# A change to a kernel

A Trainium2 kernel in raw Bass. Each change is traced through the code before it is run; then its result is given, and at the end why.

## The inputs

From the reference program:

~~~python
kernel_name = 'mk_conv_preact_d4_conv_nchw64_r2_ab813c'
~~~

The reference program's inputs, by name, type and shape:

~~~text
x: float32 [16, 32, 32, 32]
L0_conv_codebooks: float32 [8, 512, 32]
L1_conv_w_hidden: float32 [192, 32]
L1_conv_b_hidden: float32 [192]
L1_conv_w_dw: float32 [192, 3, 3]
L1_conv_b_dw: float32 [192]
L1_conv_w_proj: float32 [32, 64]
L1_conv_b_proj: float32 [32]
L1_conv_ln_w: float32 [64]
L1_conv_ln_b: float32 [64]
L2_conv_w_ud: float32 [32, 32, 9]
L2_conv_b_ud: float32 [32]
L2_conv_w_du: float32 [32, 32, 9]
L2_conv_b_du: float32 [32]
L2_conv_w_lr: float32 [32, 32, 9]
L2_conv_b_lr: float32 [32]
L2_conv_w_rl: float32 [32, 32, 9]
L2_conv_b_rl: float32 [32]
L3_conv_w_off: float32 [18, 32, 3, 3]
L3_conv_b_off: float32 [18]
L3_conv_g_gn_off: float32 [18]
L3_conv_b_gn_off: float32 [18]
L3_conv_w_dsc: float32 [32, 32, 9, 1]
L3_conv_b_dsc: float32 [32]
L3_conv_g_gn: float32 [32]
L3_conv_b_gn: float32 [32]
~~~

## The kernel

This version passes the check below. Parts that the changes do not touch are left out, as marked.

~~~python
from contextlib import ExitStack
import concourse.bass as bass
from concourse import mybir
F32 = mybir.dt.float32
BF16 = mybir.dt.bfloat16
F16 = mybir.dt.float16
U32 = mybir.dt.uint32
ALU = mybir.AluOpType
ACT = mybir.ActivationFunctionType
AX_X = mybir.AxisListType.X
P = 128
B, C, H, W = 16, 32, 32, 32
G = P // C
J = B // G
HW = H * W
BANK = 512
EPS = 1e-5
START = 1
NC, K = 8, 512
HALF = HW // 2
# ... lines 21 to 24 left out
UNITS = 2 * J
ALL = UNITS * NC
# ... lines 27 to 34 left out
FIRST_CONSTS = ("part_mask", "eps")
FAR = ("pool", "act", "act", "act")
KEPT = 4
# ... lines 38 to 45 stand in the diff
        def t(name, shape, dt=F32):
            return ctx.enter_context(nc.sbuf_tensor("l0_" + name, shape, dt))
        semaphores = []
        def sem(name):
            semaphores.append(ctx.enter_context(nc.semaphore("l0_" + name)))
            return semaphores[-1]
        res = t("res", [P, UNITS, HALF])
        stats = t("stats", [P, J, 2, 6])
        mv = t("mv", [P, J, 2])
        std = t("std", [P, J])
        rstd = t("rstd", [P, J])
# ... lines 57 to 96 left out
        s_gn = [sem("gn_first"), sem("gn_rest")]
        s_std = sem("std")
# ... lines 99 to 117 left out
        s_signed = sem("signed")
        s_last = sem("last_onehots")
# ... lines 120 to 125 stand in the diff
            if isinstance(v, int) and not 0 <= v < ALL:
                return None
            return v, (i - n) % UNITS, par if i >= n else 1 - par
        def periods(period, drain):
            for w in range(ALL):
                stage, i = divmod(w, UNITS)
                period(w, i, True, stage % 2, (stage + 1) // 2 if stage else None)
            for i in range(drain):
                period(ALL + i, i, False, 0, None)
        block = ctx.enter_context(nc.Block())
        @block.sync
        def _(sp):
            def load_x(j):
                for g in range(G):
                    sp.dma_start(X[C * g:C * g + C, j * HW:(j + 1) * HW],
                                 io["x"][J * g + j].rearrange("c h w -> c (h w)")).then_inc(s_x[j], 16)
# ... lines 142 to 273 left out
        def _(act):
# ... lines 275 to 286 left out
            nc.scalar.copy(row_slot[:, 0, :], pick_csq[:, 0, :]).then_inc(s_row, 1)
            nc.scalar.copy(stage_row[:], pick_csq[:]).then_inc(s_row, 1)
            act.wait_ge(s_first, START + 16 * (1 + len(FIRST_CONSTS)))
            def deviation(n, js):
                act.wait_ge(s_gn[n], START + 3 * len(js))
                nc.scalar.activation(std[:, js.start:js.stop], mv[:, js.start:js.stop, 1], ACT.Sqrt,
                                     bias=eps[:]).then_inc(s_std, 1)
            deviation(0, range(1))
            def distance(v, i, n):
                g = FARS["act"][n]
                nc.scalar.activation(away[:, n, :], ib16[:, i % 2, g, :], ACT.Abs,
                                     bias=minus_iota[:, 1:2]).then_inc(s_away, 1)
            def far(v, i, n):
                act.wait_ge(s_away, START + v * len(FARS["act"]) + (n + 1))
                nc.scalar.activation(onehot[:, i % 2, FARS["act"][n], 1, :], away[:, n, :], ACT.Relu,
# ... lines 302 to 307 stand in the diff
                        act.wait_ge(s_score, START + w * TILES + END[k])
                        nc.scalar.activation(gain[:, at:at + GROUPS[k], :], ps[:, at:at + GROUPS[k], PAIRED:],
                                             ACT.Relu).then_inc(s_gain, 1)
                    if isinstance(w, int) and w == 0 and k == 3:
                        deviation(1, range(1, J))
                        act.wait_ge(s_in, START + 16 * (len(CONSTS) - len(FIRST_CONSTS)))
                    if k == 1 and mid:
                        v, vi, vp = mid
                        act.wait_ge(s_steps, START + v + 1)
                        if not isinstance(v, int) or v >= KEPT:
                            act.wait_ge(s_signed, START + v - (KEPT - 1))
                        nc.scalar.copy(step[:, vi % KEPT, :], ps[:, PICK, :]).then_inc(s_step, 1)
# ... lines 320 to 327 left out
                    if k == 5 and late:
# ... lines 329 to 332 left out
                        nc.scalar.activation(signed[:], ps[:, PICK, :], ACT.Sign,
                                             bias=const["minus_tiny"][:]).then_inc(s_sign, 1)
# ... lines 335 to 342 left out
        def _(pool):
# ... lines 344 to 347 left out
            nc.gpsimd.tensor_scalar(cb[:, :, 0], cb_left[:, :, 0], 0.5, None, ALU.mult).then_inc(s_cbp, 1)
            nc.gpsimd.tensor_scalar(cb[:, :, 1], cb_left[:, :, 1], -0.5, None, ALU.mult).then_inc(s_cbp, 1)
            count = 4
            left, other = cb, cb_left
            for a in range(PARTS):
# ... lines 353 to 356 left out
                if a + 1 < PARTS:
                    for kind in range(2):
                        pool.wait_ge(s_cbp, START + count)
                        nc.gpsimd.tensor_tensor(other[:, :, kind], left[:, :, kind], cbp[:, :, kind, a],
# ... lines 361 to 366 stand in the diff
                xi = X[:, i * HALF:(i + 1) * HALF]
                nc.gpsimd.tensor_tensor(xi, xi, res[:, i, :], ALU.add).then_inc(s_kept, 1)
            pool.wait_ge(s_ct, START + 16 * G)
            nc.gpsimd.tensor_tensor(ct[:, :, PAIRED:], ct[:, :, PAIRED:], ct[:, :, :PAIRED],
                                    ALU.subtract).then_inc(s_diff, 1)
# ... lines 372 to 414 left out
        def _(dve):
# ... lines 416 to 507 left out
            def settle(v, i):
                dve.wait_ge(s_sign, START + v + 1)
                nc.vector.tensor_tensor(signed[:], signed[:], step[:, i % KEPT, :], ALU.mult).then_inc(s_signed, 1)
                dve.wait_ge(s_signed, START + v + 1)
                nc.vector.tensor_tensor(res[:, i, :], res[:, i, :], signed[:], ALU.subtract).then_inc(s_res, 1)
            def leave(i):
# ... lines 514 to 519 stand in the diff
                early, fresh, mid, done = (back(w, i, par, n) for n in (1, 2, 3, 5))
                if early:
# ... lines 522 to 535 left out
                if mid:
# ... lines 537 to 539 left out
                                            ALU.add).then_inc(s_off, 1)
                    dve.wait_ge(s_off, START + v + 1)
# ... lines 542 to 551 stand in the diff
HID = 6 * C
QC = 2 * C
PADW = W + 2
# ... lines 555 to 557 left out
OUT_BANK = 2
# ... lines 559 to 566 stand in the diff
            return ctx.enter_context(nc.sbuf_tensor("l1_" + name, shape, dt))
        semaphores = []
# ... lines 569 to 579 stand in the diff
        wh, wd, fa, fb, fc, lnw, lnb, wp, bp = (w1[name] for name in L1_WEIGHTS)
        wc = t("wc", [P, 3, HID])
        qkv = t("qkv", [P, G, TOKT, HID])
        qf = t("qf", [PRODS, 2, BANK])
        prod = t("prod", [PRODS, 2, BANK])
        msum = t("msum", [P, TOKT])
        mean = t("mean", [P, TOKT])
        cen = t("cen", [P, TOKT, QC])
        sq = t("sq", [P, TOKT, QC])
        vsum = t("vsum", [P, TOKT])
        pstd = t("pstd", [P, TOKT])
        prstd = t("prstd", [P, TOKT])
# ... lines 592 to 600 stand in the diff
        s_xtd = sem("xtd")
        s_xi = [sem(f"xi{g}") for g in range(G)]
        s_conv = sem("conv")
        s_qkv = sem("qkv")
# ... lines 605 to 608 left out
        s_ln = sem("ln")
        s_sq = sem("sq")
        s_pstd = sem("pstd")
        s_pool = sem("pool")
        s_tr = sem("tr")
# ... lines 614 to 616 left out
        s_out = sem("out")
        LN_STEPS = 7
        ACT_TAPS = 9 - G
# ... lines 620 to 630 stand in the diff
            def inside(g):
                for u in range(2):
                    sp.dma_start(xr[PIX * u + C:PIX * u + REST, g, :], io["l1_inside"][u]).then_inc(s_xi[g], 16)
            def tap(g, n):
                kx, ky = divmod(n, 3)
                rows = slice(C * g, C * g + C)
                if n < 8:
                    sp.dma_start(xi[C * (n % 4):C * (n % 4) + C, n // 4, g, :],
                                 xt[rows, kx, ky, :]).then_inc(s_xi[g], 16)
                else:
                    halves = xt[rows, kx, ky, :].rearrange("p (a u t) -> p u a t", u=2, t=P)
                    for u in range(2):
                        sp.dma_start(xr[PIX * u:PIX * u + C, g, :].rearrange("p (a t) -> p a t", t=P),
# ... lines 644 to 651 stand in the diff
                            sp.wait_ge(s_xtd, START + (n - FIRST_ACT_TAPS) + 1)
                    tap(g, n)
            for j in range(1, J):
                sp.wait_ge(s_xta, START + (j - 1) * ACT_TAPS + ACT_TAPS + FIRST_ACT_TAPS)
                sp.wait_ge(s_xtd, START + (j - 1) * (9 - ACT_TAPS) + (9 - ACT_TAPS) + (9 - FIRST_ACT_TAPS))
                for g in range(G):
                    sp.wait_ge(s_conv, START + (j - 1) * (G * PAIRS) + PAIRS * (g + 1))
# ... lines 659 to 671 stand in the diff
                        pe.wait_ge(s_qkv, START + done - 1 + py % 2)
                    for n in range(2):
                        for u in range(2):
                            at = P * (2 * py + u)
                            pe.matmul(ps[:, CONV_BANKS[py % 2] + u, 0:HID], xi[:, n, g, at:at + P], wc[:, n, :],
                                      start=(n == 0), stop=False)
                for py in (2 * pair, 2 * pair + 1):
                    for u in range(2):
                        rows = slice(PIX * u, PIX * u + REST)
                        mm = pe.matmul(ps[:, CONV_BANKS[py % 2] + u, 0:HID], xr[rows, g, P * py:P * (py + 1)],
                                       wc[rows, 2, :], start=False, stop=True)
                    mm.then_inc(s_conv, 1)
            def dft(g, j, first):
                pe.wait_ge(s_qkv, START + j * (G * PAIRS) + (g + 1) * PAIRS)
                pe.wait_ge(s_prod, START + j * (2 * G) + 2 * g)
                if not first or g >= 1:
                    pe.wait_ge(s_ln, START + j * (G * LN_STEPS) + ((g - 1) * LN_STEPS + 3))
                if g == 2 and not first:
                    pe.wait_ge(s_biased, START + j * 2)
                for m, at in ((fa, 0), (fb, QC)):
                    if at and (not first or g >= 2):
                        pe.wait_ge(s_yt, START + j * G + (g - 1))
                    for h in range(2):
                        rows = slice(PIX * h, PIX * (h + 1))
                        pe.matmul(ps[0:PRODS, 2 + 2 * h + (at > 0), :], m[rows, :],
                                  qkv[rows, g, :, at:at + QC], start=True, stop=True).then_inc(s_dft, 1)
            def inverse(g, j):
                pe.wait_ge(s_prod, START + j * (2 * G) + (2 * g + 2))
                for h in range(2):
                    mm = pe.matmul(ps[PIX * h:PIX * (h + 1), 4, :], fc[:], prod[:, h, :],
                                   start=True, stop=True)
                mm.then_inc(s_inv, 1)
            def turn(g, j, next_dft=True):
                pe.wait_ge(s_pool, START + j * (3 * G) + (3 * G) + (3 * g + 3))
                if next_dft:
                    pe.wait_ge(s_prod, START + j * (2 * G) + 2 * (g + 2))
                for py in range(PAIRS):
                    mm = pe.transpose(ps[:, 5, P * py:P * (py + 1)],
                                      y[3][:, 2 * py:2 * py + 2, :].rearrange("p t c -> p (t c)"), ident[:])
                mm.then_inc(s_tr, 1)
            def project(j):
                pe.wait_ge(s_yt, START + (j + 1) * G)
                for g in range(G):
                    for u in range(2):
                        rows = slice(QC * u, QC * (u + 1))
# ... lines 717 to 721 left out
            for j in range(J):
                for g in range(G):
                    ahead = (g + 1, j) if g + 1 < G else (0, j + 1) if j + 1 < J else None
                    behind = (g - 1, j) if g else (G - 1, j - 1) if j else None
                    dft(g, j, j == 0)
                    if ahead is not None:
                        conv(*ahead, 0)
# ... lines 729 to 731 left out
                    if ahead is not None:
                        conv(*ahead, 1)
# ... lines 734 to 736 left out
            turn(G - 1, J - 1, False)
# ... lines 738 to 753 stand in the diff
                    act.wait_ge(s_pool, START + j * (3 * G) + 3 * (g + 1))
                    at = CONV_BANKS[py % 2]
                    nc.scalar.copy(qkv[:, g, 2 * py:2 * py + 2, :], ps[:, at:at + 2, 0:HID]).then_inc(s_qkv, 1)
            def copy_yt(g, j):
                act.wait_ge(s_tr, START + j * G + (g + 1))
                act.wait_ge(s_proj, START + j)
                nc.scalar.copy(yt[:, g, :], ps[:, 5, :]).then_inc(s_yt, 1)
            def add_bias(j):
                act.wait_ge(s_proj, START + j + 1)
                act.wait_ge(s_out, START + j * PAIRS)
                for u in range(2):
                    nc.scalar.activation(biased[:, u, :], ps[:, OUT_BANK + u, :], ACT.Identity,
                                         bias=bp[:]).then_inc(s_biased, 1)
            copy_qkv(0, 0, (0, 1, 2, 3))
            for j in range(J):
                for g in range(G):
                    ahead = (g + 1, j) if g + 1 < G else (0, j + 1) if j + 1 < J else None
                    behind = (g - 1, j) if g else (G - 1, j - 1) if j else None
                    for h in range(2):
                        act.wait_ge(s_dft, START + j * (4 * G) + (4 * g + h + 1))
                        act.wait_ge(s_prod, START + j * (2 * G) + (max(0, 2 * g - 1 + h) if g else 0))
                        nc.scalar.copy(qf[:, h, :], ps[0:PRODS, 2 + 2 * h, :]).then_inc(s_qf, 1)
                    if ahead is not None:
                        copy_qkv(*ahead, (0, 1))
                    if g == 1 and j:
                        add_bias(j - 1)
                    act.wait_ge(s_ln, START + j * (G * LN_STEPS) + (g * LN_STEPS + 4))
                    nc.scalar.activation(pstd[:], vsum[:], ACT.Sqrt, bias=eps[:],
                                         scale=1.0 / QC).then_inc(s_pstd, 1)
                    if ahead is not None:
                        copy_qkv(*ahead, (2, 3))
                    if behind is not None:
                        copy_yt(*behind)
# ... lines 787 to 806 stand in the diff
                    pool.wait_ge(s_ln, START + j * (G * LN_STEPS) + (g * LN_STEPS + 6))
                    nc.gpsimd.tensor_tensor(y[1][:], y[0][:], lnw[:, None, :].to_broadcast([P, TOKT, QC]),
                                            ALU.mult).then_inc(s_pool, 1)
                    pool.wait_ge(s_ln, START + j * (G * LN_STEPS) + (g * LN_STEPS + 7))
                    pool.wait_ge(s_tr, START + j * G + g)
# ... lines 812 to 841 stand in the diff
                    dve.wait_ge(s_biased, START + j * 2 + (u + 1))
                    src = biased[:, u, :].rearrange("p (a x r c) -> p x a r c", x=2, r=PATCH, c=PATCH)
# ... lines 844 to 851 stand in the diff
                        nc.vector.tensor_tensor(prod[:, h, :], qf[:, h, :], ps[0:PRODS, 3 + 2 * h, :],
                                                ALU.mult).then_inc(s_prod, 1)
                    base = g * LN_STEPS
                    patches = ps[:, 4, :].rearrange("p (t c) -> p t c", c=QC)
                    dve.wait_ge(s_inv, START + j * G + (g + 1))
                    nc.vector.tensor_reduce(msum[:], patches, AX_X, ALU.add).then_inc(s_ln, 1)
                    dve.wait_ge(s_ln, START + j * (G * LN_STEPS) + (base + 1))
                    nc.vector.tensor_scalar(mean[:], msum[:], 1.0 / QC, None, ALU.mult).then_inc(s_ln, 1)
# ... lines 860 to 870 stand in the diff
                    nc.vector.reciprocal(prstd[:], pstd[:]).then_inc(s_ln, 1)
# ... lines 872 to 884 stand in the diff
ROW = BLK + 2
SHIFTS = (-1, 0, 1)
STEPS = H - 1
DIRS = 4
def load_columns(eng, xz, xi, j, groups, at, done):
    flat = xz[:, j].rearrange("p y x -> p (y x)")
    for g in groups:
# ... lines 892 to 899 stand in the diff
        def t(name, shape, dt=F32):
# ... lines 901 to 918 stand in the diff
        s_zero = sem("zero")
# ... lines 920 to 923 left out
        s_out = sem("out")
        s_next = sem("next_stats")
        s_next_std = sem("next_std")
# ... lines 927 to 946 left out
        def leave(copy, e, turn, half, wait):
            wait(s_turned, START + 2 * turn + half + 1)
            for n in ((0, 1) if e == "dve" else (2, 3)):
                src, dst = bank(turn, n, half)
# ... lines 951 to 964 left out
        def _(pool):
            for seq in (rows, columns):
                for edge in (0, ROW - 1):
                    nc.gpsimd.memset(seq[:, :, :, edge:edge + 1], 0.0).then_inc(s_border, 1)
# ... lines 969 to 972 left out
        def _(pe):
            def part(n):
                return slice(C * n, C * n + C)
# ... lines 976 to 985 stand in the diff
                pe.wait_ge(s_left[e], START + 4)
            pe.wait_ge(s_in, START + 32)
            def step(d, i, parity, n):
# ... lines 989 to 994 left out
                for k, shift in enumerate(SHIFTS):
# ... lines 996 to 1013 left out
            for half in range(2):
                for g in range(G):
                    for r in range(G):
                        b = J * g + 2 * half
                        mm = move(2 * r + half, r, g, columns[part(r), :, b:b + 2, 1:1 + BLK].rearrange("p x j y -> p j y x"))
# ... lines 1019 to 1028 stand in the diff
                    leave(nc.scalar.copy, "act", turn, half, act.wait_ge)
            act.wait_ge(s_next, START + 3)
            nc.scalar.activation(xstd[:, 0:1], xmv[:, 0:1, 1], ACT.Sqrt, bias=eps[:]).then_inc(s_next_std, 1)
            act.wait_ge(s_next_xz, START + 1)
            load_columns(act, xz, xi, 0, range(2, G), PIECES[0], s_xi[1])
# ... lines 1034 to 1054 stand in the diff
            def step(d, i, parity, n):
                dve.wait_ge(s_z, START + n + 1)
                z = ps[:, parity, 0:P].rearrange("p (b x) -> p b x", b=B)
                row = line(d, current(d, i))
                nc.vector.scalar_tensor_tensor(out=row, in0=z, scalar=bias[:, d:d + 1], in1=row,
# ... lines 1060 to 1104 left out
TERMS, SUMS, RAMPS, CUMS = 6, 6, 3, 2
# ... lines 1106 to 1122 left out
def block_l3(nc, ps, X, io, const, w3, ahead, s_xi, out):
    START = 0
    eps = const["eps"]
    xz, xi, xstats, xmv, std, rstd = (ahead[name] for name in ("xz", "xi", "xstats", "xmv", "std", "rstd"))
    with ExitStack() as ctx:
        def t(name, shape, dt=F32):
            return ctx.enter_context(nc.sbuf_tensor("l3_" + name, shape, dt))
        def sem(name):
            return ctx.enter_context(nc.semaphore("l3_" + name))
# ... lines 1132 to 1136 left out
        stats = t("stats", [P, 2, 2, 6])
        mv = t("mv", [P, 2, 2])
# ... lines 1139 to 1149 left out
        s_gn = sem("gn")
        s_shift = sem("shift")
        s_std = sem("std")
        s_xz = sem("xz")
        s_xe = sem("xe")
        s_edge = sem("edge")
# ... lines 1156 to 1176 left out
        s_out = sem("out")
# ... lines 1178 to 1322 left out
        def _(act):
# ... lines 1324 to 1327 left out
            def copy_raw(norm, j, h):
# ... lines 1329 to 1337 left out
                nc.scalar.activation(raw[:, norm, HALF * h:HALF * (h + 1)], ps[:, bank, :], ACT.Identity,
                                     bias=cols[:, 3 * norm:3 * norm + 1]).then_inc(s_raw[norm], 1)
            def group_std(norm, j):
                act.wait_ge(s_gavg[norm], START + j * 2 + 2)
                nc.scalar.activation(gstat[:, norm, 2:3], ps[:, SIDE, 1:2], ACT.Sqrt,
                                     bias=eps[:]).then_inc(s_gstd[norm], 1)
# ... lines 1344 to 1440 left out
        def _(pool):
            a, b = MID, MID + W
            def extend(j):
                image = xe[:, j]
# ... lines 1445 to 1495 left out
        def _(dve):
# ... lines 1497 to 1510 left out
            def moments(norm, j, h):
                dve.wait_ge(s_raw[norm], START + j * 2 + (h + 1))
                nc.vector.bn_stats(stats[:, norm, h, :], raw[:, norm, HALF * h:HALF * (h + 1)]).then_inc(s_gs[norm], 1)
                if h == 1:
                    dve.wait_ge(s_gs[norm], START + j * GS + 2)
                    nc.vector.bn_aggr(mv[:, norm, :], stats[:, norm]).then_inc(s_gs[norm], 1)
# ... lines 1517 to 1553 left out
            for p in range(PASSES):
                j, h = divmod(p, 2)
                for n, (k, m) in enumerate(ITEMS):
# ... lines 1557 to 1561 left out
                    for e in range(2):
# ... lines 1563 to 1569 left out
                        dst = grid(term[:, q % TERMS, :])
# ... lines 1571 to 1636 left out
def lay_out(inputs, np):
# ... lines 1638 to 1651 left out
    part, stage = lane % C // NC, lane % NC
# ... lines 1653 to 1657 left out
    wh, wdw = np.asarray(inputs["L1_conv_w_hidden"]), np.asarray(inputs["L1_conv_w_dw"])
# ... lines 1659 to 1718 left out
    at = np.arange(P)
# ... lines 1720 to 1725 left out
def build_program(nc, io, out):
    with ExitStack() as ctx:
        def t(name, shape, dt=F32):
            return ctx.enter_context(nc.sbuf_tensor(name, shape, dt))
# ... lines 1730 to 1746 stand in the diff
    import concourse.bacc as bacc
# ... lines 1748 to 1750 left out
    io = {n: nc.dram_tensor("in_" + n, a.shape, mybir.dt.from_np(a.dtype), kind="ExternalInput").ap()
          for n, a in arrays.items()}
    out = nc.dram_tensor("out", (B, C, H, W), F32, kind="ExternalOutput").ap()
    build_program(nc, io, out)
    r = run_bass_kernel_spmd(nc, [{"in_" + n: a for n, a in arrays.items()}], core_ids=[0])
    return r.results[0]["out"]
~~~

## The check

Each version is built for the chip and then run in the instruction-level simulator with its race detector on. The run must end, and the outputs must be finite and agree with the reference within bounds. A version can fail by a data race, a semaphore race, a deadlock, NaN or inf, wrong values, a read of memory that it has not written, or a refusal by the build. The simulator fills memory that was never written with NaN and refuses most reads of bytes that still belong to an earlier tile. The race detector takes semaphore waits and drains, with what follows from them, as order. Queue order serves between TensorE's matmuls and transposes, except in the row-tile case below; on another engine it does not order a compute instruction's write after an earlier compute instruction's read, whatever the distance. It also counts as data races, when nothing orders them, two engines on one PSUM bank and 32-partition quadrant, reads included; two matmuls from different row tiles of one tiling mode into one bank and quadrant; and two Pool instructions in which different Q7 cores both read or both write the same 16 partitions, the cores being counted from each operand's start partition. A wait on an engine's compute instruction covers its earlier compute instructions. Most reads of SBUF or PSUM bytes last written under another tensor's name are refused, padding included.

## Change 1, to the kernel above

~~~diff
--- before.py
+++ after.py
@@ -38,8 +38,9 @@
 DRAIN = 5
 LATE_HOTS = (G - 2 + G, G - 2 + G + 2 * G)
 LOWEST = -3.0e38
-def block_l0(nc, ps, X, io, const, w1):
+def block_l0(nc, ps, X, io, const, w1, next1):
     START = 0
+    xpad, nstats, nmv, nstd, nrstd = (next1[name] for name in ("xpad", "stats", "mv", "std", "rstd"))
     ident16, iota, eps = const["ident16"], const["iota"], const["eps"]
     minus_iota, one, block_ones = const["minus_iota"], const["one"], const["block_ones"]
     with ExitStack() as ctx:
@@ -120,6 +121,10 @@
         s_out = sem("out")
         s_later = sem("later_weights")
         s_alone = sem("alone")
+        s_next = sem("next_stats")
+        s_next_std = sem("next_std")
+        s_next_x = sem("next_image")
+        s_border = sem("next_border")
         FARS = {e: [g for g in range(G) if FAR[g] == e] for e in sorted(set(FAR))}
         def back(w, i, par, n):
             v = w - n
@@ -302,6 +307,9 @@
                                      bias=one[:], scale=-1.0).then_inc(s_far["act"], 1)
             def period(w, i, scoring, par, use):
                 early, fresh, mid, late = (back(w, i, par, n) for n in (1, 2, 3, 4))
+                if isinstance(w, int) and w == ALL + 2:
+                    act.wait_ge(s_next, START + 3)
+                    nc.scalar.activation(nstd[:, 0:1], nmv[:, 0:1, 1], ACT.Sqrt, bias=eps[:]).then_inc(s_next_std, 1)
                 for k in range(SLOTS):
                     if scoring:
                         at = WIDE * (k % 2)
@@ -361,6 +369,11 @@
                                                 ALU.subtract).then_inc(s_cbp, 1)
                     count += 2
                     left, other = other, left
+            for edge in (0, H + 1):
+                nc.gpsimd.memset(xpad[:, :, edge, :], 0.0).then_inc(s_border, 1)
+            for edge in (0, W + 1):
+                nc.gpsimd.memset(xpad[:, :, 1:H + 1, edge:edge + 1], 0.0).then_inc(s_border, 1)
+            pool.wait_ge(s_border, START + 4)
             pool.wait_ge(s_in, START + 16 * (len(CONSTS) - len(FIRST_CONSTS)))
             for i in range(UNITS):
                 pool.wait_ge(s_res, START + i + 1)
@@ -514,6 +527,19 @@
                 dve.wait_ge(s_res, START + ALL + i + 1)
                 xi = X[:, i * HALF:(i + 1) * HALF]
                 nc.vector.tensor_tensor(xi, xi, res[:, i, :], ALU.subtract).then_inc(s_out, 1)
+            def next_moments():
+                dve.wait_ge(s_out, START + 2)
+                for h in range(2):
+                    nc.vector.bn_stats(nstats[:, 0, h, :], X[:, h * HALF:(h + 1) * HALF]).then_inc(s_next, 1)
+                dve.wait_ge(s_next, START + 2)
+                nc.vector.bn_aggr(nmv[:, 0, :], nstats[:, 0]).then_inc(s_next, 1)
+            def next_image():
+                dve.wait_ge(s_next_std, START + 1)
+                nc.vector.reciprocal(nrstd[:, 0:1], nstd[:, 0:1]).then_inc(s_next, 1)
+                dve.wait_ge(s_next, START + 4)
+                nc.vector.tensor_scalar(xpad[:, 0, 1:H + 1, 1:W + 1],
+                                        X[:, 0:HW].rearrange("p (y x) -> p y x", x=W),
+                                        nmv[:, 0, 0:1], nrstd[:, 0:1], ALU.subtract, ALU.mult).then_inc(s_next_x, 1)
             def drain(w, i, scoring, par, use):
                 if scoring:
                     return period(w, i, scoring, par, use)
@@ -542,10 +568,15 @@
                     dve.wait_ge(s_product, START + v)
                     nc.vector.tensor_tensor(product[:, vi % 2, :], res[:, vi, :], step[:, vi % KEPT, :],
                                             ALU.mult).then_inc(s_product, 1)
+                if i == 1:
+                    next_moments()
+                if i == 2:
+                    next_image()
                 if done:
                     leave(done[1])
             periods(drain, DRAIN)
             dve.wait_ge(s_out, START + UNITS)
+            dve.wait_ge(s_next_x, START + 1)
 PATCH = 8
 PAIRS = H // PATCH
 TOKT = HW // P
@@ -559,8 +590,10 @@
 PIX = PATCH * PATCH
 PRODS = 4 + 4 * (PIX - 4) // 2
 L1_WEIGHTS = ("l1_wh", "l1_wd", "l1_fa", "l1_fb", "l1_fc", "l1_lnw", "l1_lnb", "l1_wp", "l1_bp")
-def block_l1(nc, ps, X, io, const, w1):
+def block_l1(nc, ps, X, io, const, w1, next1, next2):
     START = 0
+    xpad, stats, mv, std, rstd = (next1[name] for name in ("xpad", "stats", "mv", "std", "rstd"))
+    nstats, nmv, nstd, nrstd = (next2[name] for name in ("stats", "mv", "std", "rstd"))
     ident, eps = const["ident"], const["eps"]
     with ExitStack() as ctx:
         def t(name, shape, dt=F32):
@@ -569,11 +602,6 @@
         def sem(name):
             semaphores.append(ctx.enter_context(nc.semaphore("l1_" + name)))
             return semaphores[-1]
-        stats = t("stats", [P, J, 2, 6])
-        mv = t("mv", [P, J, 2])
-        std = t("std", [P, J])
-        rstd = t("rstd", [P, J])
-        xpad = t("xpad", [P, J, H + 2, PADW])
         xt = t("xt", [P, 3, 3, HW])
         xi = t("xi", [P, 2, G, HW])
         xr = t("xr", [PIX + REST, G, HALF])
@@ -592,9 +620,12 @@
         y = [t(f"y{i}", [P, TOKT, QC]) for i in range(4)]
         yt = t("yt", [P, G, BANK])
         biased = t("biased", [P, 2, BANK])
-        s_border = sem("border")
         s_wc = sem("wc")
-        s_gn = [sem("gn_first"), sem("gn_rest")]
+        s_gn = sem("gn_rest")
+        s_direct = {e: sem("direct_" + e) for e in ("act", "dve", "pool")}
+        s_next = sem("next_stats")
+        s_next_std = sem("next_std")
+        s_next_xn = sem("next_xn")
         s_std = sem("std")
         s_xn = sem("xn")
         s_xta = sem("xta")
@@ -620,11 +651,27 @@
         FIRST_ACT_TAPS = 3
         TAP_LOADS = 16 * 10
         INSIDE_LOADS = 16 * 2
+        def loads(g, j):
+            return INSIDE_LOADS + TAP_LOADS * (j + (g > 0))
         def lay_tap(copy, n, j):
             kx, ky = divmod(n, 3)
             image = xpad[:, bass.ds(j, 1), ky:ky + H, kx:kx + W].rearrange("p j y x -> p (j y) x")
             src = image.rearrange("p (a r) (b c) -> p a b r c", r=PATCH, c=PATCH)
             return copy(xt[:, kx, ky, :].rearrange("p (a b r c) -> p a b r c", a=PAIRS, b=PAIRS, r=PATCH), src)
+        DIRECT = {"act": (0, 1, 2), "dve": (3, 4, 5, 6, 8), "pool": (7,)}
+        def direct(copy, e):
+            for n in DIRECT[e]:
+                kx, ky = divmod(n, 3)
+                src = xpad[0:C, 0, ky:ky + H, kx:kx + W].rearrange("p (a r) (b c) -> p a b r c", r=PATCH, c=PATCH)
+                if n < 8:
+                    dst = xi[C * (n % 4):C * (n % 4) + C, n // 4, 0, :]
+                    copy(dst.rearrange("p (a b r c) -> p a b r c", a=PAIRS, b=PAIRS, r=PATCH),
+                         src).then_inc(s_direct[e], 1)
+                else:
+                    for u in range(2):
+                        dst = xr[PIX * u:PIX * u + C, 0, :].rearrange("p (a b r c) -> p a b r c", a=PAIRS, b=PAIRS // 2,
+                                                                      r=PATCH)
+                        copy(dst, src[:, :, 2 * u:2 * u + 2]).then_inc(s_direct[e], 1)
         block = ctx.enter_context(nc.Block())
         @block.sync
         def _(sp):
@@ -644,8 +691,10 @@
                                      halves[:, u]).then_inc(s_xi[g], 16)
             for g in range(G):
                 inside(g)
-                for n in (3, 0, 4, 1, 5, 2, 6, 7, 8) if g == 0 else range(9):
-                    if g == 0:
+                if g == 0:
+                    continue
+                for n in (3, 0, 4, 1, 5, 2, 6, 7, 8) if g == 1 else range(9):
+                    if g == 1:
                         if n < FIRST_ACT_TAPS:
                             sp.wait_ge(s_xta, START + n + 1)
                         else:
@@ -659,13 +708,17 @@
                     for n in range(9):
                         tap(g, n)
             for g in range(G):
-                sp.wait_ge(s_xi[g], START + INSIDE_LOADS + TAP_LOADS * J)
+                sp.wait_ge(s_xi[g], START + loads(g, J - 1))
         @block.tensor
         def _(pe):
             pe.wait_ge(s_wc, START + 1)
             def conv(g, j, pair):
                 if pair == 0:
-                    pe.wait_ge(s_xi[g], START + INSIDE_LOADS + (j + 1) * TAP_LOADS)
+                    pe.wait_ge(s_xi[g], START + loads(g, j))
+                    if g == 0 and j == 0:
+                        pe.wait_ge(s_direct["act"], START + 3)
+                        pe.wait_ge(s_direct["dve"], START + 6)
+                        pe.wait_ge(s_direct["pool"], START + 1)
                 done = (j * G + g) * PAIRS + 2 * pair
                 for py in (2 * pair, 2 * pair + 1):
                     if done:
@@ -738,16 +791,12 @@
             project(J - 1)
         @block.scalar
         def _(act):
-            for i, js in enumerate((range(1), range(1, J))):
-                act.wait_ge(s_gn[i], START + 3 * len(js))
-                nc.scalar.activation(std[:, js.start:js.stop], mv[:, js.start:js.stop, 1], ACT.Sqrt,
-                                     bias=eps[:]).then_inc(s_std, 1)
-                if i == 0:
-                    act.wait_ge(s_xn, START + 1)
-                    act.wait_ge(s_border, START + 4)
-                    for n in range(FIRST_ACT_TAPS):
-                        lay_tap(nc.scalar.copy, n, 0).then_inc(s_xta, 1)
-            act.wait_ge(s_xn, START + J)
+            direct(nc.scalar.copy, "act")
+            for n in range(FIRST_ACT_TAPS):
+                lay_tap(nc.scalar.copy, n, 0).then_inc(s_xta, 1)
+            act.wait_ge(s_gn, START + 3 * (J - 1))
+            nc.scalar.activation(std[:, 1:], mv[:, 1:, 1], ACT.Sqrt, bias=eps[:]).then_inc(s_std, 1)
+            act.wait_ge(s_xn, START + J - 1)
             def copy_qkv(g, j, pairs):
                 for py in pairs:
                     act.wait_ge(s_conv, START + j * (G * PAIRS) + (g * PAIRS + py + 1))
@@ -787,20 +836,23 @@
                     if j + 1 < J:
                         if g == 0:
                             for i in range(G):
-                                act.wait_ge(s_xi[i], START + INSIDE_LOADS + (j + 1) * TAP_LOADS)
+                                act.wait_ge(s_xi[i], START + loads(i, j))
                         for n in range(3 * g, min(3 * g + 3, ACT_TAPS)):
                             lay_tap(nc.scalar.copy, n, j + 1).then_inc(s_xta, 1)
+                    if (g, j) == (2, J - 1):
+                        act.wait_ge(s_next, START + 3 * (J - 1))
+                        nc.scalar.activation(nstd[:, 0:J - 1], nmv[:, 0:J - 1, 1], ACT.Sqrt,
+                                             bias=eps[:]).then_inc(s_next_std, 1)
             copy_yt(G - 1, J - 1)
             add_bias(J - 1)
         @block.gpsimd
         def _(pool):
-            for edge in (0, H + 1):
-                nc.gpsimd.memset(xpad[:, :, edge, :], 0.0).then_inc(s_border, 1)
-            for edge in (0, W + 1):
-                nc.gpsimd.memset(xpad[:, :, 1:H + 1, edge:edge + 1], 0.0).then_inc(s_border, 1)
+            direct(nc.gpsimd.tensor_copy, "pool")
             pool.sem_inc(s_pool, 3 * G)
             for j in range(J):
                 for g in range(G):
+                    if (g, j) == (G - 1, J - 1):
+                        break
                     v = qkv[:, g, :, 2 * QC:3 * QC]
                     pool.wait_ge(s_ln, START + j * (G * LN_STEPS) + (g * LN_STEPS + 3))
                     nc.gpsimd.tensor_tensor(sq[:], cen[:], cen[:], ALU.mult).then_inc(s_pool, 1)
@@ -812,30 +864,26 @@
                     nc.gpsimd.tensor_tensor(y[3][:], y[2][:], v, ALU.mult).then_inc(s_pool, 1)
         @block.vector
         def _(dve):
-            for i, js in enumerate((range(1), range(1, J))):
-                for j in js:
-                    for h in range(2):
-                        at = j * HW + h * HALF
-                        nc.vector.bn_stats(stats[:, j, h, :], X[:, at:at + HALF]).then_inc(s_gn[i], 1)
-                dve.wait_ge(s_gn[i], START + 2 * len(js))
-                for j in js:
-                    nc.vector.bn_aggr(mv[:, j, :], stats[:, j]).then_inc(s_gn[i], 1)
-                dve.wait_ge(s_std, START + i + 1)
-                nc.vector.reciprocal(rstd[:, js.start:js.stop], std[:, js.start:js.stop]).then_inc(s_gn[i], 1)
-                dve.wait_ge(s_gn[i], START + 3 * len(js) + 1)
-                for j in js:
-                    nc.vector.tensor_scalar(xpad[:, j, 1:H + 1, 1:W + 1],
-                                            X[:, j * HW:(j + 1) * HW].rearrange("p (y x) -> p y x", x=W),
-                                            mv[:, j, 0:1], rstd[:, j:j + 1], ALU.subtract,
-                                            ALU.mult).then_inc(s_xn, 1)
-                if i == 0:
-                    dve.wait_ge(s_xn, START + 1)
-                    dve.wait_ge(s_border, START + 4)
-                    for n in range(FIRST_ACT_TAPS, 9):
-                        lay_tap(nc.vector.tensor_copy, n, 0).then_inc(s_xtd, 1)
-                    nc.vector.tensor_tensor(wc[:], wd[:], wh[:],
-                                            ALU.mult).then_inc(s_wc, 1)
-            dve.wait_ge(s_xn, START + J)
+            direct(nc.vector.tensor_copy, "dve")
+            nc.vector.tensor_tensor(wc[:], wd[:], wh[:], ALU.mult).then_inc(s_wc, 1)
+            for n in range(FIRST_ACT_TAPS, 9):
+                lay_tap(nc.vector.tensor_copy, n, 0).then_inc(s_xtd, 1)
+            for j in range(1, J):
+                for h in range(2):
+                    at = j * HW + h * HALF
+                    nc.vector.bn_stats(stats[:, j, h, :], X[:, at:at + HALF]).then_inc(s_gn, 1)
+            dve.wait_ge(s_gn, START + 2 * (J - 1))
+            for j in range(1, J):
+                nc.vector.bn_aggr(mv[:, j, :], stats[:, j]).then_inc(s_gn, 1)
+            dve.wait_ge(s_std, START + 1)
+            nc.vector.reciprocal(rstd[:, 1:], std[:, 1:]).then_inc(s_gn, 1)
+            dve.wait_ge(s_gn, START + 3 * (J - 1) + 1)
+            for j in range(1, J):
+                nc.vector.tensor_scalar(xpad[:, j, 1:H + 1, 1:W + 1],
+                                        X[:, j * HW:(j + 1) * HW].rearrange("p (y x) -> p y x", x=W),
+                                        mv[:, j, 0:1], rstd[:, j:j + 1], ALU.subtract,
+                                        ALU.mult).then_inc(s_xn, 1)
+            dve.wait_ge(s_xn, START + J - 1)
             def add_output(j):
                 xj = X[:, bass.ds(j * HW, HW)].rearrange("p (a r b c) -> p b a r c", r=PATCH, b=PAIRS, c=PATCH)
                 for u in range(2):
@@ -844,8 +892,28 @@
                     for x in range(2):
                         nc.vector.tensor_tensor(xj[:, 2 * u + x], xj[:, 2 * u + x], src[:, x],
                                                 ALU.add).then_inc(s_out, 1)
+            def next_moments():
+                dve.wait_ge(s_out, START + PAIRS * (J - 1))
+                for j in range(J - 1):
+                    for h in range(2):
+                        at = j * HW + h * HALF
+                        nc.vector.bn_stats(nstats[:, j, h, :], X[:, at:at + HALF]).then_inc(s_next, 1)
+                dve.wait_ge(s_next, START + 2 * (J - 1))
+                for j in range(J - 1):
+                    nc.vector.bn_aggr(nmv[:, j, :], nstats[:, j]).then_inc(s_next, 1)
+            def next_images():
+                dve.wait_ge(s_next_std, START + 1)
+                nc.vector.reciprocal(nrstd[:, 0:J - 1], nstd[:, 0:J - 1]).then_inc(s_next, 1)
+                dve.wait_ge(s_next, START + 3 * (J - 1) + 1)
+                for j in range(J - 1):
+                    nc.vector.tensor_scalar(flat[:, j, 0:HW], X[:, j * HW:(j + 1) * HW], nmv[:, j, 0:1],
+                                            nrstd[:, j:j + 1], ALU.subtract, ALU.mult).then_inc(s_next_xn, 1)
+            flat = xpad.rearrange("p j y x -> p j (y x)")
             for j in range(J):
                 for g in range(G):
+                    last = (g, j) == (G - 1, J - 1)
+                    if last:
+                        next_images()
                     for h in range(2):
                         dve.wait_ge(s_dft, START + j * (4 * G) + (4 * g + h + 3))
                         dve.wait_ge(s_qf, START + j * (2 * G) + (2 * g + h + 1))
@@ -860,11 +928,14 @@
                     dve.wait_ge(s_ln, START + j * (G * LN_STEPS) + (base + 2))
                     nc.vector.tensor_tensor(cen[:], patches, mean[:, :, None].to_broadcast([P, TOKT, QC]),
                                             ALU.subtract).then_inc(s_ln, 1)
+                    if last:
+                        dve.wait_ge(s_ln, START + j * (G * LN_STEPS) + (base + 3))
+                        nc.vector.tensor_tensor(sq[:], cen[:], cen[:], ALU.mult).then_inc(s_pool, 1)
                     dve.wait_ge(s_pool, START + j * (3 * G) + (3 * G) + (3 * g + 1))
                     nc.vector.tensor_reduce(vsum[:], sq[:], AX_X, ALU.add).then_inc(s_ln, 1)
                     if j + 1 < J and g < 2:
                         for i in range(G):
-                            dve.wait_ge(s_xi[i], START + INSIDE_LOADS + (j + 1) * TAP_LOADS)
+                            dve.wait_ge(s_xi[i], START + loads(i, j))
                         for n in range(ACT_TAPS + 2 * g, ACT_TAPS + 2 * g + 2):
                             lay_tap(nc.vector.tensor_copy, n, j + 1).then_inc(s_xtd, 1)
                     dve.wait_ge(s_pstd, START + j * G + (g + 1))
@@ -872,13 +943,25 @@
                     dve.wait_ge(s_ln, START + j * (G * LN_STEPS) + (base + 5))
                     nc.vector.tensor_tensor(y[0][:], cen[:], prstd[:, :, None].to_broadcast([P, TOKT, QC]),
                                             ALU.mult).then_inc(s_ln, 1)
+                    if last:
+                        dve.wait_ge(s_ln, START + j * (G * LN_STEPS) + (base + 6))
+                        nc.vector.tensor_tensor(y[1][:], y[0][:], lnw[:, None, :].to_broadcast([P, TOKT, QC]),
+                                                ALU.mult).then_inc(s_pool, 1)
                     dve.wait_ge(s_pool, START + j * (3 * G) + (3 * G) + (3 * g + 2))
                     nc.vector.tensor_tensor(y[2][:], y[1][:], lnb[:, None, :].to_broadcast([P, TOKT, QC]),
                                             ALU.add).then_inc(s_ln, 1)
+                    if last:
+                        dve.wait_ge(s_ln, START + j * (G * LN_STEPS) + (base + 7))
+                        dve.wait_ge(s_tr, START + j * G + g)
+                        nc.vector.tensor_tensor(y[3][:], y[2][:], qkv[:, g, :, 2 * QC:3 * QC],
+                                                ALU.mult).then_inc(s_pool, 1)
                     if g == 1 and j:
                         add_output(j - 1)
+                    if (g, j) == (2, J - 1):
+                        next_moments()
             add_output(J - 1)
             dve.wait_ge(s_out, START + PAIRS * J)
+            dve.wait_ge(s_next_xn, START + J - 1)
 TAPS = 9
 MARGIN = TAPS // 2
 BLK = W // G
@@ -892,8 +975,10 @@
         for kx in range(3):
             eng.dma_start(xi[C * kx:C * kx + C, g, at],
                           flat[C * g:C * g + C, kx + at.start:kx + at.stop]).then_inc(done, 16)
-def block_l2(nc, ps, X, io, const, w3, ahead, s_xi):
+def block_l2(nc, ps, X, io, const, w3, ahead, s_xi, next2, xn):
     START = 0
+    stats, mv, std, rstd = (next2[name] for name in ("stats", "mv", "std", "rstd"))
+    last = J - 1
     ident, eps = const["ident"], const["eps"]
     xz, xi, xstats, xmv, xstd, xrstd = (ahead[name] for name in ("xz", "xi", "xstats", "xmv", "std", "rstd"))
     with ExitStack() as ctx:
@@ -901,18 +986,13 @@
             return ctx.enter_context(nc.sbuf_tensor("l2_" + name, shape, dt))
         def sem(name):
             return ctx.enter_context(nc.semaphore("l2_" + name))
-        stats = t("stats", [P, J, 2, 6])
-        mv = t("mv", [P, J, 2])
-        std = t("std", [P, J])
-        rstd = t("rstd", [P, J])
-        xn = t("xn", [P, J, HW])
         rows = t("rows", [P, H, B, ROW])
         columns = t("columns", [P, W, B, ROW])
         wt = t("wt", [P, DIRS, len(SHIFTS), P])
         bias = t("bias", [P, DIRS])
         s_in = sem("in")
         s_border = sem("border")
-        s_gn = [sem("gn_first"), sem("gn_rest")]
+        s_gn = sem("gn")
         s_std = sem("std")
         s_xn = sem("xn")
         s_later = sem("later_weights")
@@ -976,10 +1056,11 @@
             def move(dst, n, q, moving):
                 return pe.matmul(ps[part(q), dst, :], ident[part(n), part(n)], moving, start=True, stop=True)
             for half in range(2):
-                pe.wait_ge(s_xn, START + 2 * half + 2)
+                if half:
+                    pe.wait_ge(s_xn, START + 1)
                 for q in range(G):
                     for g in range(G):
-                        image = xn[part(g), 2 * half:2 * half + 2].rearrange("p j (y x q) -> p q j y x", q=G, x=BLK)
+                        image = xn[part(g), 2 * half:2 * half + 2, 0:HW].rearrange("p j (y x q) -> p q j y x", q=G, x=BLK)
                         mm = move(2 * g + half, g, q, image[:, q])
                 mm.then_inc(s_turned, 1)
             for e in s_left:
@@ -1019,10 +1100,8 @@
                 mm.then_inc(s_turned, 1)
         @block.scalar
         def _(act):
-            for half in range(2):
-                act.wait_ge(s_gn[half], START + 6)
-                nc.scalar.activation(std[:, 2 * half:2 * half + 2], mv[:, 2 * half:2 * half + 2, 1], ACT.Sqrt,
-                                     bias=eps[:]).then_inc(s_std, 1)
+            act.wait_ge(s_gn, START + 3)
+            nc.scalar.activation(std[:, last:], mv[:, last:, 1], ACT.Sqrt, bias=eps[:]).then_inc(s_std, 1)
             act.wait_ge(s_border, START + 4)
             for turn in range(2):
                 for half in range(2):
@@ -1034,21 +1113,16 @@
         @block.vector
         def _(dve):
             dve.sem_inc(s_line, 1)
-            for half in range(2):
-                js = range(2 * half, 2 * half + 2)
-                for j in js:
-                    for h in range(2):
-                        at = j * HW + h * HALF
-                        nc.vector.bn_stats(stats[:, j, h, :], X[:, at:at + HALF]).then_inc(s_gn[half], 1)
-                dve.wait_ge(s_gn[half], START + 4)
-                for j in js:
-                    nc.vector.bn_aggr(mv[:, j, :], stats[:, j]).then_inc(s_gn[half], 1)
-                dve.wait_ge(s_std, START + half + 1)
-                nc.vector.reciprocal(rstd[:, js.start:js.stop], std[:, js.start:js.stop]).then_inc(s_gn[half], 1)
-                dve.wait_ge(s_gn[half], START + 7)
-                for j in js:
-                    nc.vector.tensor_scalar(xn[:, j, :], X[:, j * HW:(j + 1) * HW], mv[:, j, 0:1], rstd[:, j:j + 1],
-                                            ALU.subtract, ALU.mult).then_inc(s_xn, 1)
+            for h in range(2):
+                at = last * HW + h * HALF
+                nc.vector.bn_stats(stats[:, last, h, :], X[:, at:at + HALF]).then_inc(s_gn, 1)
+            dve.wait_ge(s_gn, START + 2)
+            nc.vector.bn_aggr(mv[:, last, :], stats[:, last]).then_inc(s_gn, 1)
+            dve.wait_ge(s_std, START + 1)
+            nc.vector.reciprocal(rstd[:, last:], std[:, last:]).then_inc(s_gn, 1)
+            dve.wait_ge(s_gn, START + 4)
+            nc.vector.tensor_scalar(xn[:, last, 0:HW], X[:, last * HW:], mv[:, last, 0:1], rstd[:, last:],
+                                    ALU.subtract, ALU.mult).then_inc(s_xn, 1)
             dve.wait_ge(s_border, START + 4)
             for half in range(2):
                 leave(nc.vector.tensor_copy, "dve", 0, half, dve.wait_ge)
@@ -1730,17 +1804,21 @@
         X = t("X", [P, J * HW])
         ps = ctx.enter_context(nc.psum_tensor("ps", [P, 8, BANK], F32))
         const = {name: t("c_" + name, list(io[name].shape), io[name].dtype) for name in CONSTS}
+        moments = lambda name: {"stats": t(name + "_stats", [P, J, 2, 6]), "mv": t(name + "_mv", [P, J, 2]),
+                                "std": t(name + "_std", [P, J]), "rstd": t(name + "_rstd", [P, J])}
+        next1, next2 = moments("l1"), moments("l2")
+        next1["xpad"] = t("l1_xpad", [P, J, H + 2, PADW])
         with ExitStack() as early:
             w1 = {name: early.enter_context(nc.sbuf_tensor("w_" + name, list(io[name].shape), F32))
                   for name in L1_WEIGHTS}
-            block_l0(nc, ps, X, io, const, w1)
-            block_l1(nc, ps, X, io, const, w1)
+            block_l0(nc, ps, X, io, const, w1, next1)
+            block_l1(nc, ps, X, io, const, w1, next1, next2)
         w3 = {name: t("w_" + name, list(io[name].shape), F32) for name in L3_WEIGHTS}
         ahead = {"xz": t("l3_xz", [P, J, H + 2, PADW]), "xi": t("l3_xi", [3 * C, G, (H + 2) * PADW]),
                  "xstats": t("l3_xstats", [P, J, 2, 6]), "xmv": t("l3_xmv", [P, J, 2]),
                  "std": t("l3_std", [P, J]), "rstd": t("l3_rstd", [P, J])}
         s_xi = [ctx.enter_context(nc.semaphore("l3_xi_" + name)) for name in ("upper_sp", "upper_act", "lower_sp", "lower_act", "rest")]
-        block_l2(nc, ps, X, io, const, w3, ahead, s_xi)
+        block_l2(nc, ps, X, io, const, w3, ahead, s_xi, next2, next1["xpad"].rearrange("p j y x -> p j (y x)"))
         block_l3(nc, ps, X, io, const, w3, ahead, s_xi, out)
 def kernel(**inputs):
     import numpy as np
~~~

### Trace

1. Hunks in order.
   - l0: `next1` tensors, four new semaphores, ACT `nstd` at `w == ALL + 2`, Pool memsets of `xpad` borders, DVE `next_moments` and `next_image` in `drain`, and a tail wait on `s_next_x`.
   - l1: local stats and `xpad` removed. `s_direct`, `s_next*`, `loads` and `direct` added. SP skips taps for g = 0 of image 0. PE waits change in `conv`. The ACT and DVE prologues are rewritten.
   - l1, last group: the three Pool operations move to DVE, still incrementing `s_pool`. DVE gets `next_moments` and `next_images`.
   - l2: only image 3 is normalised there. `xn` becomes a flat view of `xpad`, and PE waits for `s_xn` only at half 1.
   - build: `moments` and `xpad` are allocated outside the blocks.

2. l0 DVE counts. UNITS = 8 and ALL = 64. Drain trips w = 64..68 call `leave` for units 3, 4, 5, 6, 7. Units 0..2 leave in the first drain trip, w = 64, in lines that are left out. At w = 65, `wait_ge(s_out, START + 2)` therefore needs units 0 and 1, which are image 0. bn_stats take `s_next` to 1 and 2, bn_aggr to 3, reciprocal to 4. The waits of 2, 3 and 4 match.

3. Does ACT at w = 66 block DVE? It waits for `s_next` 3, which DVE gives at w = 65. DVE's mid at w = 65 uses the step that ACT copies at w = 65, before that wait. DVE needs `s_next_std` only at w = 66, after its mid. No cycle appears in the printed lines.

4. Who fills `xpad` before `direct` reads it? Pool writes rows 0 and 33 and the two edge columns, then waits for `s_border` 4. DVE writes the interior of image 0 and waits for `s_next_x` 1. Both waits come inside l0's block, and other engines' results already cross between blocks at its end. The tensor name stays `l1_xpad`.

5. `direct` shapes. n = 0..7 write `xi[32*(n%4):…, n//4, 0]`, matching `tap`. n = 8 has destination (a=4, b=2, r=8, c=8) = 512 elements, with source columns b = 2u, 2u+1, the same as the halves in `tap`. Increments are ACT 3, DVE 4 + 2 = 6, Pool 1, as PE waits. Each copy has one input, and starts are 0, 32, 64 or 96.

6. Pool core check. Tap 7 writes partitions 96..127 with cores 0 and 1, while the later `sq` writes them with cores 6 and 7. Between them lies Pool's wait for `s_ln` 3, reached through `s_direct["pool"]`, PE conv, ACT `copy_qkv`, `dft`, `inverse` and DVE. That chain orders them.

7. Tap loads. `loads(0,0)` = 32, and `loads(1,0)` = 192. For j = 3 the values are 512 and 672. SP issues no taps for (0,0), so the totals fit. Waits before overwriting `xt` use `loads(i, j)`: for i = 0, j = 0 nothing read `xt`. SP reloads `xi[..0..]` only after `s_conv`, hence after the direct copies.

8. Prologue of l1. 6 bn_stats + 3 aggr = 9, which is ACT's wait. The reciprocal gives 10, which is DVE's. `s_xn` reaches 3 = J - 1, and both engines wait for that. The removed border and first-image waits are covered by step 4.

9. l1 look-ahead. `add_output(0..2)` gives `s_out` 12 by (1,3), so the wait PAIRS*3 is met. `s_next` goes to 6, 9 and 10, matching the waits. Overwriting `xpad` images 0..2 at (3,3) follows every `lay_tap` of them, through the taps' loads and convs.

10. Last group and `s_pool`. The base is 12. Pool gives 3 per group, so its last increment, `y[3]` of (2,3), is the one that makes 12 + 36 + 9 = 57. DVE then adds 58, 59 and 60. `turn(2,3)` waits for 57, `turn(3,3)` for 60.

11. Can the wait for 57 be met by a different increment? DVE has waited for 56 at (2,3). It then runs `y[2]`, `next_moments`, `next_images`, the products, the sums and `cen`, and increments `s_pool` with `sq`. Its waits there are `s_out`, `s_next`, `s_next_std`, `s_dft`, `s_qf`, `s_inv` and `s_ln`. ACT's `nstd` waits only for `s_next`. `copy_qkv(3,3)` needs `s_pool` 48. None of these names Pool's `y[3]` of (2,3).

12. The remaining path is `s_inv` 16. If PE runs `turn(2,3)` before `inverse(3,3)`, the former's wait for 57 orders Pool's increment first. If `inverse(3,3)` comes first, DVE's `sq` may make 57 while Pool still writes `y[3]`, and `turn` then reads it. The deciding PE lines 729 to 731 and 734 to 736 are left out. ACT's printed order is `copy_qkv (0,1)`, `pstd`, `copy_qkv (2,3)`, `copy_yt(*behind)`. It suits a PE that runs inverse between the convs and turn after them. On the other side, `turn` has its own `s_prod` wait, which would be redundant after inverse.

13. DVE's own waits of 58 and 59 cannot be met without Pool's 57, because DVE has contributed exactly 1 and 2 by then. The writes of `y[1]`, `y[2]` and `y[3]` are guarded by those and by `s_tr` 15.

14. l2. bn_stats 2, aggr 3, reciprocal 4 match their waits. PE's half 0 reads images 0 and 1, written in l1, where DVE waited for `s_next_xn` 3. Half 1 waits for `s_xn` 1. The view `0:HW` of 1156 splits as before.

15. Space. `xpad` adds 18496 bytes to l0, l2 and l3, while l2 drops the 16384 of its own `xn`. The totals cannot be formed.

16. Weighing. Counts, shapes and handovers close. The exposed place is `s_pool`, now incremented by two engines with no printed edge from Pool's 57th increment to DVE's first. If PE inverts before it turns, as ACT's order suggests, PE's wait for 57 can be met by either, a semaphore race. The forecast leans that way, with real weight left on a pass.

Verdict before the run: it fails with a semaphore race (chance of passing: 48 in 100).

### Result

The version failed with a semaphore race.

~~~text
SemaphoreRace: DVE (I-17312) increments semaphore 178:l1_pool from 57 to 58 and is not ordered after PE (I-16343)'s wait for it >= 57, which can be met by Pool (I-16895) (incremented it to 57) and also by this update: on hardware the wait may pass after either.
~~~

## Trying a fix

Steps 12 and 16 found it: DVE's `sq` is the update from 57 to 58, Pool's `y[3]` of (2,3) the increment to 57, and PE's wait in `turn(2,3)` the one for 57. DVE must first wait for Pool's 57.

~~~diff
--- before.py
+++ after.py
@@ -931,4 +931,5 @@
                     if last:
                         dve.wait_ge(s_ln, START + j * (G * LN_STEPS) + (base + 3))
+                        dve.wait_ge(s_pool, START + j * (3 * G) + (3 * G) + 3 * g)
                         nc.vector.tensor_tensor(sq[:], cen[:], cen[:], ALU.mult).then_inc(s_pool, 1)
                     dve.wait_ge(s_pool, START + j * (3 * G) + (3 * G) + (3 * g + 1))
~~~

At (3,3) the new wait is for 36 + 12 + 9 = 57, so DVE's three increments follow those that PE counted. Pool's 57th needs only DVE's steps of (2,3) and `s_tr` 14 from `turn(1,3)`, so no cycle appears. No count or space changes. The remaining risk is a fault later in the last group or in l2, which the stop hid. Chance of passing: 88 in 100.

The patched version passed the check.

The run confirms that DVE's wait for 57 closes the race and that no deadlock or later fault was hidden; the patched version was not run on a chip. The patch cures the fault. It gives up only the overlap of the last group's `sq` with Pool's `y[3]` of (2,3), since DVE's next wait, for 58, needed that increment anyway. The forecast's "so no cycle appears" rested on left-out PE lines for the place of `turn(1,3)`.

## Why change 1 failed

The rule for a wait for at least a count is that an increment which it did not count, but which could meet it in place of one that it counted, must be ordered after the wait or after the increments that it counted. The message applies it to the semaphore, and DVE's first increment had neither order. Before the change Pool alone incremented `s_pool` after its `sem_inc`, so each count named one instruction.

A chip could be harmed: PE could transpose `y[3]` while Pool writes it. The engines run independently, as the Trainium skill's architecture overview says. The DVE work placed before `sq` makes that likely rare (not run).

The trace in hindsight. The forecast was right, and by the real cause. Steps 10 to 12 decided it, and they hold. Step 12 rested on left-out PE lines and inferred the order from ACT's. The result settles that doubt: nothing orders DVE's update after PE's wait. The printed `s_prod` wait in `turn(2, 3)`, 24 + 8 = 32, equals that of `inverse(3, 3)`, so it gave no firm evidence of order. Step 13 holds for DVE's own waits at 58 and 59; the race was at PE's wait. The patched version supplies the order after the counted increment and leaves the order of PE's calls as it was.

To carry over. When some operations of a counted sequence move to another engine but keep the same semaphore, check for every wait on the old engine's last counts whether the new engine's first increment could meet it. A wait by the new engine for one count less does not suffice; a wait for the old engine's full count before that first increment does, and so does an order of that increment after the wait that it could meet.
